# Order of the turns on the shared PSUM bank within a round of the fused graph-attention and expert-FFN kernel

A Trainium2 kernel in raw Bass, reviewed for correctness before it was run.

## The reference

~~~python
import numpy as np
import jax
import jax.numpy as jnp
def _softmax(x, axis=-1):
    return jax.nn.softmax(x, axis=axis)
def _gelu(x):
    return jax.nn.gelu(x, approximate=True)
def _silu(x):
    return jax.nn.silu(x)
def _sigmoid(x):
    return jax.nn.sigmoid(x)
def _layernorm(x, axis=-1, eps=1e-05):
    m = jnp.mean(x, axis=axis, keepdims=True)
    v = jnp.var(x, axis=axis, keepdims=True)
    return (x - m) / jnp.sqrt(v + eps)
def _scatter_add(tgt, idx, src, axis=0):
    return tgt.at[idx].add(src)
def _segment_sum(src, seg, n):
    return jax.ops.segment_sum(src, seg, n)
kernel_name = 'mk_adj_ffn_d1_adj_r2_5cd2df'
def setup_inputs(seed: int=0):
    np.random.seed(seed)
    _w = jnp.asarray
    def _rec_inputs():
        import jax
        import jax.numpy as jnp
        _gk = jax.random.key(seed)
        x = -0.0005207 + 1.001 * jax.random.normal(jax.random.fold_in(_gk, 1), (8, 1024, 128), jnp.float32)
        _a = jax.random.bernoulli(jax.random.fold_in(_gk, 2), 0.015625, (1024, 1024))
        _a = jnp.logical_or(_a, jnp.swapaxes(_a, -1, -2))
        _a = jnp.logical_or(_a, jnp.eye(1024, dtype=bool))
        adj = _a.astype(jnp.int32)
        return (x, adj)
    x, adj = _rec_inputs()
    def _L0_gnn_setup():
        import jax, jax.numpy as jnp
        import numpy as np
        import math
        CHUNK = 128
        NUM_HEADS = 4
        EPS = 1e-05
        key = jax.random.key(seed)
        ks = jax.random.split(key, 12)
        B, N, F = (4, 1024, 128)
        x = jax.random.normal(ks[0], (B, N, F), dtype=jnp.float32)
        adj_matrix = jax.random.randint(ks[1], (N, N), 0, 2, dtype=jnp.int32)
        s = 1.0 / math.sqrt(F)
        Wq = jax.random.normal(ks[2], (F, F), dtype=jnp.float32) * s
        bq = jnp.zeros((F,), dtype=jnp.float32)
        Wk = jax.random.normal(ks[3], (F, F), dtype=jnp.float32) * s
        bk = jnp.zeros((F,), dtype=jnp.float32)
        Wv = jax.random.normal(ks[4], (F, F), dtype=jnp.float32) * s
        bv = jnp.zeros((F,), dtype=jnp.float32)
        Wo = jax.random.normal(ks[5], (F, F), dtype=jnp.float32) * s
        bo = jnp.zeros((F,), dtype=jnp.float32)
        gamma = jnp.ones((F,), dtype=jnp.float32)
        beta = jnp.zeros((F,), dtype=jnp.float32)
        return {'x': x, 'adj_matrix': adj_matrix, 'Wq': Wq, 'bq': bq, 'Wk': Wk, 'bk': bk, 'Wv': Wv, 'bv': bv, 'Wo': Wo, 'bo': bo, 'gamma': gamma, 'beta': beta}
    _L0_gnn_all = _L0_gnn_setup()
    _L0_gnn_in = {k: v for k, v in _L0_gnn_all.items() if k in ('Wq', 'bq', 'Wk', 'bk', 'Wv', 'bv', 'Wo', 'bo', 'gamma', 'beta')}
    del _L0_gnn_all
    def _L0_ffn_setup():
        import jax, jax.numpy as jnp
        import numpy as np
        B, S, D, E, H, K = (4, 2048, 128, 8, 256, 2)
        key = jax.random.key(seed)
        ks = jax.random.split(key, 6)
        x = jax.random.normal(ks[0], (B, S, D), jnp.float32)
        Wg = jax.random.normal(ks[1], (D, E), jnp.float32) * 0.02
        bg = jnp.zeros((E,), jnp.float32)
        W1 = jax.random.normal(ks[2], (E, D, H), jnp.float32) * 0.02
        b1 = jnp.zeros((E, H), jnp.float32)
        W2 = jax.random.normal(ks[3], (E, H, D), jnp.float32) * 0.02
        b2 = jnp.zeros((E, D), jnp.float32)
        return {'x': x, 'Wg': Wg, 'bg': bg, 'W1': W1, 'b1': b1, 'W2': W2, 'b2': b2}
    _L0_ffn_all = _L0_ffn_setup()
    _L0_ffn_in = {k: v for k, v in _L0_ffn_all.items() if k in ('Wg', 'bg', 'W1', 'b1', 'W2', 'b2')}
    del _L0_ffn_all
    return {'x': x, 'adj': adj, 'L0_gnn_Wq': _L0_gnn_in['Wq'], 'L0_gnn_bq': _L0_gnn_in['bq'], 'L0_gnn_Wk': _L0_gnn_in['Wk'], 'L0_gnn_bk': _L0_gnn_in['bk'], 'L0_gnn_Wv': _L0_gnn_in['Wv'], 'L0_gnn_bv': _L0_gnn_in['bv'], 'L0_gnn_Wo': _L0_gnn_in['Wo'], 'L0_gnn_bo': _L0_gnn_in['bo'], 'L0_gnn_gamma': _L0_gnn_in['gamma'], 'L0_gnn_beta': _L0_gnn_in['beta'], 'L0_ffn_Wg': _L0_ffn_in['Wg'], 'L0_ffn_bg': _L0_ffn_in['bg'], 'L0_ffn_W1': _L0_ffn_in['W1'], 'L0_ffn_b1': _L0_ffn_in['b1'], 'L0_ffn_W2': _L0_ffn_in['W2'], 'L0_ffn_b2': _L0_ffn_in['b2']}
def reference(x, adj, L0_gnn_Wq, L0_gnn_bq, L0_gnn_Wk, L0_gnn_bk, L0_gnn_Wv, L0_gnn_bv, L0_gnn_Wo, L0_gnn_bo, L0_gnn_gamma, L0_gnn_beta, L0_ffn_Wg, L0_ffn_bg, L0_ffn_W1, L0_ffn_b1, L0_ffn_W2, L0_ffn_b2):
    import jax
    import jax.numpy as jnp
    def _L0_gnn_ref(x, adj_matrix, Wq, bq, Wk, bk, Wv, bv, Wo, bo, gamma, beta):
        import jax, jax.numpy as jnp
        import numpy as np
        import math
        CHUNK = 128
        NUM_HEADS = 4
        EPS = 1e-05
        B, N, Fin = x.shape
        H = NUM_HEADS
        Dout = Wq.shape[0]
        Dh = Dout // H
        Nc = N // CHUNK
        q = (x @ Wq.T + bq).reshape(B, N, H, Dh).transpose(0, 2, 1, 3)
        k = (x @ Wk.T + bk).reshape(B, N, H, Dh).transpose(0, 2, 1, 3)
        v = (x @ Wv.T + bv).reshape(B, N, H, Dh).transpose(0, 2, 1, 3)
        kc = k.reshape(B, H, Nc, CHUNK, Dh)
        vc = v.reshape(B, H, Nc, CHUNK, Dh)
        scores = jnp.einsum('bhnd,bhjcd->bhnjc', q, kc) / jnp.sqrt(jnp.asarray(Dh, dtype=q.dtype))
        scores = jnp.clip(scores, -10.0, 10.0)
        mask = adj_matrix.reshape(N, Nc, CHUNK)[None, None]
        scores = jnp.where(mask == 0, jnp.asarray(-10.0, scores.dtype), scores)
        attn = jax.nn.softmax(scores, axis=-1)
        ctx = jnp.einsum('bhnjc,bhjcd->bhnd', attn, vc)
        ctx = ctx.transpose(0, 2, 1, 3).reshape(B, N, Dout)
        out = ctx @ Wo.T + bo
        out = out + x
        mu = jnp.mean(out, axis=-1, keepdims=True)
        var = jnp.mean(jnp.square(out - mu), axis=-1, keepdims=True)
        out = (out - mu) * jax.lax.rsqrt(var + EPS) * gamma + beta
        return out
    def _L0_ffn_ref(x, Wg, bg, W1, b1, W2, b2):
        import jax, jax.numpy as jnp
        import numpy as np
        B, S, D, E, H, K = (4, 2048, 128, 8, 256, 2)
        Bv, Sv, Dv = x.shape
        gate_scores = x @ Wg + bg
        _, idx = jax.lax.top_k(gate_scores, K)
        mask = jax.nn.one_hot(idx, E, dtype=x.dtype).sum(axis=-2)
        xf = x.reshape(-1, Dv)
        mf = mask.reshape(-1, E)
        h = jax.nn.gelu(jnp.einsum('td,edh->teh', xf, W1) + b1[None], approximate=False)
        y = jnp.einsum('teh,ehd->ted', h, W2) + b2[None]
        out = jnp.einsum('ted,te->td', y, mf)
        return out.reshape(Bv, Sv, Dv)
    x = x + _L0_gnn_ref(_layernorm(x, axis=-1), adj, L0_gnn_Wq, L0_gnn_bq, L0_gnn_Wk, L0_gnn_bk, L0_gnn_Wv, L0_gnn_bv, L0_gnn_Wo, L0_gnn_bo, L0_gnn_gamma, L0_gnn_beta)
    x = x + _L0_ffn_ref(_layernorm(x, axis=-1), L0_ffn_Wg, L0_ffn_bg, L0_ffn_W1, L0_ffn_b1, L0_ffn_W2, L0_ffn_b2)
    return x
_drawn_inputs = setup_inputs
def setup_inputs(seed=0):
    import zlib
    import numpy as np
    out = dict(_drawn_inputs(seed))
    spreads = {'L0_gnn_bq': (0.0, 0.1),
     'L0_gnn_bk': (0.0, 2.0),
     'L0_gnn_bv': (0.0, 0.1),
     'L0_gnn_bo': (0.0, 0.279),
     'L0_gnn_gamma': (1.0, 0.2),
     'L0_gnn_beta': (0.0, 0.1),
     'L0_ffn_bg': (0.0, 0.1),
     'L0_ffn_b1': (0.0, 0.574),
     'L0_ffn_b2': (0.0, 0.1)}
    factors = {}
    for name, (base, spread) in spreads.items():
        noise = np.random.default_rng([zlib.crc32(name.encode()), seed]).standard_normal(out[name].shape)
        drawn = base * np.exp(spread * noise) if base else spread * noise
        out[name] = jnp.asarray(drawn.astype(out[name].dtype))
    for name, factor in factors.items():
        out[name] = (out[name] * factor).astype(out[name].dtype)
    return out
~~~

## The kernel before

This version passed the check below.

Parts that the change does not touch are left out, as marked.

~~~python
from contextlib import ExitStack
import numpy as np
import concourse.bass as bass
from concourse import mybir
F32 = mybir.dt.float32
F32R = mybir.dt.float32r
BF16 = mybir.dt.bfloat16
I32 = mybir.dt.int32
U32 = mybir.dt.uint32
ALU = mybir.AluOpType
ACT = mybir.ActivationFunctionType
P = 128
BATCH, SEQ, D = 8, 1024, 128
HEADS, DH = 4, 32
EXPERTS, HIDDEN = 8, 256
BLOCK = 512
TILES = BLOCK // P
BLOCKS = BATCH * SEQ // BLOCK
CHUNKS = SEQ // P
STEPS = CHUNKS * HEADS // 2
SQUARES = BLOCK // DH
SLICES = EXPERTS * HIDDEN // P
BURST = SLICES // 2
HALF = TILES
E_RING = 4
LN_EPS = 1e-5
SCORE_SCALE = 1.0 / float(np.sqrt(DH))
P_LOW = float(np.exp(np.float32(-10.0)))
P_HIGH = float(np.exp(np.float32(10.0)))
CONTEXT_LAG, TURN_LAG = 3, 4
PART_RING = 4
BURST_BANK = (0, 1, 2, 0, 1, 2, 1, 2)
BURST_BEFORE = (None, None, None, 0, 1, 2, 4, 5)
Y_BANK = (0, 1, 0, 2) * 2
FIRST, LAST = -3, BLOCKS + 2
LOOP_FROM, LOOP_TO = 5, 12
SHARED = [(0, "xnT", 2), (1, "x2T", -2), (2, "k", 2), (3, "gate", -2), (4, "v", 2),
          (6, "q", 2), (7, "proj", -1), (9, "b2", -2)]
AT = {name: at for at, name, _ in SHARED}
OFFSET = {name: d for _, name, d in SHARED}
class Round:
    def __init__(self, i, c):
        self.i, self.c = i, c
        self.loop = not isinstance(i, int)
        self.u = None if self.loop else 2 * i + c
    def lin(self, per, add):
        return 2 * per * self.i + (per * self.c + add)
    def par(self, d=0):
        return (self.c + d) % 2
    def twos(self, d, per, add=0):
        return per * self.i + (per * ((self.c + d) // 2 + 1) + add)
    def has(self, d):
        return self.loop or 0 <= self.u + d < BLOCKS
    def has_pair(self, s, d=0):
        return self.loop or 0 <= STEPS * self.u + s + d < STEPS * BLOCKS
    def chunk(self, s, lag):
        if (s - lag) % 2 or not self.has_pair(s, -lag):
            return None
        return (0 if s >= lag else -1), (s - lag) % STEPS // 2
    def next(self):
        return Round(self.i, self.c + 1)
    def previous(self):
        return Round(self.i, self.c - 1)
    def scored_early(self, s):
        return (s == BURST and self.has(-2)) or (s == 0 and self.has(-3))
    def upto(self, step, back=0):
        def count(u):
            return sum(1 for r in range(FIRST, u + 1) for at, _, d in SHARED
                       if 0 <= r + d < BLOCKS and (r < u or at <= step))
        if not self.loop:
            return count(self.u - back)
        per = len(SHARED)
        return self.lin(per, count(LOOP_FROM) - per * LOOP_FROM - per * back)
    def shared(self, name, back=0):
        return self.upto(AT[name], back)
SPLIT_AT = ((-2, 6), (-2, 7), (-1, 5), (-1, 7))
def ln_steps(u):
    if u.loop or u.u > 1:
        return 8, 8, 8, 8
    if u.u >= 0:
        return 8, 9, 11, 13
    return 3, 3, 3, 3
def third_now(u, s):
    if not u.loop and u.u <= 2:
        return (u.u, s) == (1, 14)
    return s == 0 and u.has(-2)
def need(eng, sem, value):
    if isinstance(value, int) and value <= 0:
        return
    eng.wait_ge(sem, value)
def rounds(eng, body):
    for u in range(FIRST, LOOP_FROM):
        body(Round(u // 2, u % 2))
    with eng.Fori((LOOP_FROM - 1) // 2, LOOP_TO // 2) as i:
        body(Round(i, 1))
        body(Round(i, 2))
    for u in range(LOOP_TO + 1, LAST + 1):
        body(Round(u // 2, u % 2))
def graph_transformer_layer(nc, x, adjT, wqT, bq, wkT, bk, wvT, bv, woT, bo, gamma, beta,
                            wg, bg, w1, b1T, w2, b2, out):
    ctx = ExitStack()
    with ctx:
        def sb(name, shape, dt=F32):
            return ctx.enter_context(nc.sbuf_tensor(name, shape, dt))
        def sem(name):
            return ctx.enter_context(nc.semaphore(name))
        def sem2(name):
            return [sem(f"{name}_{k}") for k in range(2)]
        def by_block(ap):
            return ap.rearrange("(v t p) d -> v p t d", t=TILES, p=P)
        x_blocks = by_block(x.rearrange("b n d -> (b n) d"))
        out_blocks = by_block(out.rearrange("b n d -> (b n) d"))
        scratch = nc.dram_tensor("xn_plus_bo_scratch", (BLOCKS, P, TILES, D), F32).ap()
        q_scratch = nc.dram_tensor("q_scratch", (2, P, BLOCK), F32).ap()
        k_scratch = nc.dram_tensor("k_scratch", (2, P, BLOCK), F32).ap()
        ident = sb("ident", [P, P])
        top = sb("top", [P, CHUNKS, SEQ])
        top_i = top[:].bitcast(I32)
        w_hi = sb("w_hi", [P, 4, D], F32R)
        w_lo = sb("w_lo", [P, 4, D], F32R)
        wg_hi_lo = sb("wg_hi_lo", [P, 2, EXPERTS], F32R)
        w1_hi = sb("w1_hi", [P, SLICES * P], F32R)
        w1_lo = sb("w1_lo", [P, SLICES * P], F32R)
        w2_sb = sb("w2_sb", [P, SLICES, D])
        b2_parts = [sb(f"b2_part{k}", [P, TILES * D], BF16) for k in range(3)]
        b1_sb = sb("b1_sb", [P, SLICES])
        bq_sb = sb("bq_sb", [P, 1])
        bk_sb = sb("bk_sb", [P, 1])
        rows = sb("rows", [P, 4, D])
        bv_row, bo_row, gamma_row, beta_row = (rows[:, k:k + 1, :].to_broadcast([P, TILES, D]) for k in range(4))
        bg_row = sb("bg_row", [P, 1, EXPERTS])
        expert_no = sb("expert_no", [P, 1, EXPERTS])
        minus_half = sb("minus_half", [P, TILES])
        k_stack = sb("k_stack", [P, HEADS, SEQ], F32R)
        q_stack = [sb(f"q_stack{k}", [P, HEADS, BLOCK], F32R) for k in range(2)]
        v_sb = sb("v_sb", [P, CHUNKS, D])
        one_column = sb("one_column", [P, 2, DH])
        probs = sb("probs", [P, E_RING, 2, BLOCK])
        ctx_part = sb("ctx_part", [P, PART_RING, SQUARES, DH])
        z_part = sb("z_part", [P, SQUARES, DH])
        z_inv = sb("z_inv", [P, 2, SQUARES, 1])
        ctx_sum = sb("ctx_sum", [P, 2, SQUARES, DH])
        x_in = sb("x_in", [P, TILES, D])
        xn = sb("xn", [P, TILES, D])
        xnbo = sb("xnbo", [P, TILES, D])
        xnT_hi = sb("xnT_hi", [P, BLOCK], F32R)
        xnT_lo = sb("xnT_lo", [P, BLOCK], F32R)
        q_hi = sb("q_hi", [P, BLOCK], F32R)
        q_lo = sb("q_lo", [P, BLOCK], F32R)
        k_hi = [sb(f"k_hi{k}", [P, BLOCK], F32R) for k in range(2)]
        k_lo = [sb(f"k_lo{k}", [P, BLOCK], F32R) for k in range(2)]
        v_new = [sb(f"v_new{k}", [P, HALF, D]) for k in range(2)]
        ctxT = sb("ctxT", [P, BLOCK])
        ctxT_hi = sb("ctxT_hi", [P, BLOCK], F32R)
        ctxT_lo = sb("ctxT_lo", [P, BLOCK], F32R)
        x_post = sb("x_post", [P, TILES, D])
        xnbo_post = sb("xnbo_post", [P, TILES, D])
        res = sb("res", [P, TILES, D])
        x2 = sb("x2", [P, TILES, D])
        xn2 = sb("xn2", [P, TILES, D])
        xn2T_hi = sb("xn2T_hi", [P, BLOCK], F32R)
        xn2T_lo = sb("xn2T_lo", [P, BLOCK], F32R)
        gates = sb("gates", [P, TILES, EXPERTS])
        best = sb("best", [P, TILES, 8])
        best_at = sb("best_at", [P, TILES, 8], U32)
        is_second = sb("is_second", [P, TILES, EXPERTS])
        gate_lo = sb("gate_lo", [P, TILES, EXPERTS])
        chosen = sb("chosen", [P, 2, TILES, EXPERTS])
        chosen_turn = sb("chosen_turn", [P, TILES * EXPERTS])
        chosenT = sb("chosenT", [P, TILES * EXPERTS], BF16)
        hidden = sb("hidden", [P, BURST, BLOCK])
        y_part = sb("y_part", [P, 2, TILES, D])
        y_sum = sb("y_sum", [P, 2, TILES, D])
        primed = sb("primed", [P, 1])
        def bank(name):
            return ctx.enter_context(nc.psum_tensor(name, [P, BLOCK], F32))
        scores_ps = [bank(f"scores_ps{k}") for k in range(2)]
        ctx_ps = bank("ctx_ps")
        z_ps = bank("z_ps")
        y_ps = bank("y_ps")
        shared_ps = bank("shared_ps")
        hidden_ps = [bank("hidden_ps0"), bank("hidden_ps1"), shared_ps]
        expert_ps = [hidden_ps[0], hidden_ps[1], y_ps]
        proj_loaded = sem("proj_loaded")
        rows_loaded = sem("rows_loaded")
        experts_loaded = sem("experts_loaded")
        adj_loaded = sem("adj_loaded")
        zeroed = sem("zeroed")
        passed = sem("passed")
        pool_consts = sem("pool_consts")
        split_hi = sem("split_hi")
        weights_split = sem("weights_split")
        top_raw = sem("top_raw")
        top_ready = sem("top_ready")
        score_ready = sem("score_ready")
        exp_done = sem("exp_done")
        probs_ready = sem("probs_ready")
        ctx_ready = sem("ctx_ready")
        ctx_turned = sem("ctx_turned")
        z_turned = sem("z_turned")
        z_inverted = sem("z_inverted")
        ctx_scaled = sem("ctx_scaled")
        ctx_added = sem("ctx_added")
        ctxT_ready = sem("ctxT_ready")
        ctxT_split = sem("ctxT_split")
        shared_filled = sem("shared_filled")
        shared_drained = sem("shared_drained")
        hi_ready = {n: sem(f"hi_ready_{n}") for n in ("xnT", "q", "k", "ctxT", "x2T")}
        x_loaded = sem("x_loaded")
        post_loaded = sem2("post_loaded")
        xnbo_stored = sem2("xnbo_stored")
        q_saved = sem("q_saved")
        k_saved = sem("k_saved")
        q_copied = sem("q_copied")
        k_copied = sem2("k_copied")
        v_copied = sem2("v_copied")
        y_stored = sem2("y_stored")
        ln = {}
        for n in ("first", "second", "third"):
            ln[n] = dict(stats=sb(f"ln_stats_{n}", [P, TILES, 6]), mv=sb(f"ln_mv_{n}", [P, TILES, 2]),
                         rstd=sb(f"ln_rstd_{n}", [P, TILES]), s_stats=sem(f"ln_stats_ready_{n}"),
                         s_mv=sem(f"ln_mv_ready_{n}"), s_eps=sem(f"ln_eps_added_{n}"),
                         s_rstd=sem(f"ln_rstd_ready_{n}"), s_out=sem(f"ln_out_ready_{n}"))
        xnbo_ready = sem("xnbo_ready")
        x_beta_ready = sem("x_beta_ready")
        res_ready = sem("res_ready")
        res_scaled = sem("res_scaled")
        x2_ready = sem("x2_ready")
        gate_lo_ready = sem("gate_lo_ready")
        best_ready = sem("best_ready")
        best_at_ready = sem("best_at_ready")
        ranks_ready = sem("ranks_ready")
        chosen_ready = sem("chosen_ready")
        turn_ready = sem("turn_ready")
        chosen_turned = sem("chosen_turned")
        b2_zeroed = sem("b2_zeroed")
        b2_loaded = sem("b2_loaded")
        b2_split = sem("b2_split")
# ... lines 239 to 251 left out
        W_Q, W_K, W_V, W_O = range(4)
        KEYS = HALF * P
        block = ctx.enter_context(nc.Block())
        @block.sync
        def _(sp):
# ... lines 257 to 304 left out
            def load_b2():
                sp.wait_ge(b2_zeroed, 1)
                for g in range(P // DH):
                    for t in range(TILES):
                        at = DH * g + EXPERTS * t
                        sp.dma_start(b2_stage[at:at + EXPERTS, t * D:(t + 1) * D], b2).then_inc(b2_loaded, 16)
            def body(u):
                copy = u.has(1) and (u.loop or u.u >= 1)
# ... lines 313 to 346 left out
        def _(pe):
            def fill(name, u, emit):
                (need_apart if name == "b2" else need)(pe, shared_drained, u.shared(name) + (-1))
                if name in ("xnT", "x2T") and u.has(-3):
                    need(pe, hidden_ready, u.lin(SLICES, -2 * SLICES))
                if name == "b2":
                    need_apart(pe, hidden_ready, u.lin(SLICES, BURST - 2 * SLICES))
                emit().then_inc(shared_filled, 1)
# ... lines 355 to 362 left out
            def shared_use(name, u):
                if name == "xnT":
                    need(pe, ln["first"]["s_out"], u.lin(1, 3))
                    fill(name, u, lambda: transposes(xn))
# ... lines 367 to 371 left out
                elif name == "v":
# ... lines 373 to 378 left out
                    fill(name, u, emit)
                elif name == "proj":
                    need(pe, ctxT_split, u.lin(1, 0))
                    def emit():
# ... lines 383 to 387 left out
                    fill(name, u, emit)
                elif name == "x2T":
                    need(pe, ln["third"]["s_out"], u.lin(1, -1))
                    fill(name, u, lambda: transposes(xn2))
                elif name == "gate":
                    def emit():
                        for t in range(TILES):
# ... lines 395 to 400 left out
                    fill(name, u, emit)
                elif name == "b2":
                    need_apart(pe, chosen_turned, u.lin(1, -1))
                    need(pe, b2_split, 3)
# ... lines 405 to 475 left out
            def body(u):
                for s in range(STEPS):
# ... lines 478 to 487 left out
                    if before_burst(u, s):
                        of, at = (u, BURST) if s < BURST else (u.next(), 0)
                        if of.has_pair(at):
                            both_scores(of, at)
                    for at, name, d in SHARED:
                        if at == s and u.has(d):
                            shared_use(name, u)
# ... lines 495 to 499 left out
        def _(act):
# ... lines 501 to 538 left out
            def body(u):
                for s in range(STEPS):
# ... lines 541 to 553 left out
                    if s == 5 and u.has(-1):
                        if u.has(-2):
                            need(act, shared_filled, u.shared("proj", back=1))
                        need(act, ctxT_ready, u.lin(1, 0))
                        nc.scalar.activation(ctxT_hi[:], ctxT[:], ACT.Copy).then_inc(hi_ready["ctxT"], 1)
                    for at, name, d in SHARED:
                        if at != s or not u.has(d):
                            continue
                        b = u.par(d)
                        if name == "xnT":
                            hi_part(u, name, xnT_hi[:], [(shared_filled, u.shared("q", back=1) if u.has(1) else 0)])
                        elif name == "q":
                            hi_part(u, name, q_hi[:], [(q_copied, u.lin(64, 64 * d))], bq_sb[:, 0:1])
                        elif name == "k":
                            hi_part(u, name, k_hi[b][:], [(k_copied[b], u.twos(d - 2, 64))], bk_sb[:, 0:1])
                        elif name == "x2T":
                            hi_part(u, name, xn2T_hi[:], [(hidden_pre, u.lin(SLICES, -2 * SLICES))])
                    if s in (BURST - 1, STEPS - 1) and u.has(-2):
# ... lines 572 to 574 left out
        def _(dve):
# ... lines 576 to 637 left out
            def drain(u, name):
                ps3 = shared_ps[:].rearrange("p (t d) -> p t d", t=TILES)
                if name == "xnT":
                    lo_part(u, name, xnT_lo[:], xnT_hi[:])
                elif name == "q":
# ... lines 643 to 646 left out
                elif name == "v":
# ... lines 648 to 650 left out
                    dve.tensor_tensor(v_new[b][:], ps3, bv_row, ALU.add).then_inc(shared_drained, 1)
                elif name == "proj":
                    filled(u, name)
                    need(dve, post_loaded[u.par(-1)], u.twos(-1, 32))
                    need(dve, x2_ready, u.lin(1, -1))
                    dve.tensor_tensor(res[:], ps3, xnbo_post[:], ALU.add).then_inc(shared_drained, 1)
                elif name == "x2T":
                    lo_part(u, name, xn2T_lo[:], xn2T_hi[:])
                elif name == "gate":
                    filled(u, name)
                    n = u.lin(1, -1)
# ... lines 662 to 683 left out
                    if u.has(-3):
                        need(dve, shared_filled, u.shared("b2", back=1))
                    dve.transpose(chosen_turn[:], c.rearrange("p t e -> p (t e)")).then_inc(turn_ready, 1)
                    dve.wait_ge(turn_ready, n)
                    dve.tensor_copy(chosenT[:], chosen_turn[:]).then_inc(chosen_turned, 1)
                elif name == "b2":
                    filled(u, name)
                    need(dve, y_stored[u.par(-2)], u.twos(-4, 16))
# ... lines 692 to 696 left out
            def body(u):
                for s in range(STEPS):
# ... lines 699 to 714 left out
                    if u.has_pair(s, -1):
                        probabilities(u, s)
                    for at, name, d in SHARED:
                        if at == s - 1 and u.has(d):
                            drain(u, name)
# ... lines 720 to 735 left out
                    if third_now(u, s):
                        n = u.lin(1, -1 if s == 0 else 0)
                        need(dve, x2_ready, n)
                        statistics(ln["third"], x2, n)
                        need(dve, shared_filled, u.shared("x2T", back=1) if u.has(-3) else 0)
                        normalise(ln["third"], xn2, x2, n)
                    at = ln_steps(u)
                    if s == at[0] and u.has(-1):
                        dve.wait_ge(shared_drained, u.shared("proj"))
                        statistics(ln["second"], res, u.lin(1, 0))
                    if s == at[1] and u.has(3):
# ... lines 747 to 750 left out
                    if s == at[3] and u.has(3):
                        need(dve, shared_filled, u.shared("xnT") if u.has(2) else 0)
                        need(dve, xnbo_ready, u.lin(1, 3))
                        normalise(ln["first"], xn, x_in, u.lin(1, 4))
            rounds(dve, body)
        @block.gpsimd
        def _(pool):
# ... lines 758 to 792 left out
            def add_expert(u, e, back):
                need(pool, y_masked, u.lin(EXPERTS, e + 1 - back * EXPERTS))
                need(pool, y_added, u.lin(EXPERTS, e - back * EXPERTS))
                if e == 0:
                    need(pool, shared_drained, u.shared("b2"))
                dst = y_sum[:, u.par(-back), :, :]
                nc.gpsimd.tensor_tensor(dst, dst, y_part[:, e % 2, :, :], ALU.add).then_inc(y_added, 1)
            def body(u):
                for s in range(STEPS):
# ... lines 802 to 823 left out
                    if s == 12 and u.has(-1):
                        need(pool, res_scaled, u.lin(1, 0))
                        need(pool, x_beta_ready, u.lin(1, 0))
                        if u.has(-2):
                            need(pool, shared_drained, u.shared("b2"))
                        nc.gpsimd.tensor_tensor(x2[:], res[:], x_post[:], ALU.add).then_inc(x2_ready, 1)
                    if s == 13 and u.has(3):
# ... lines 831 to 834 left out
def kernel(x, adj, L0_gnn_Wq, L0_gnn_bq, L0_gnn_Wk, L0_gnn_bk, L0_gnn_Wv, L0_gnn_bv, L0_gnn_Wo, L0_gnn_bo,
# ... lines 836 to 838 left out
    laid = dict(x=x, adjT=np.asarray(adj).T, wqT=np.asarray(L0_gnn_Wq).T, bq=L0_gnn_bq,
                wkT=np.asarray(L0_gnn_Wk).T, bk=L0_gnn_bk, wvT=np.asarray(L0_gnn_Wv).T, bv=L0_gnn_bv,
                woT=np.asarray(L0_gnn_Wo).T, bo=L0_gnn_bo, gamma=L0_gnn_gamma, beta=L0_gnn_beta,
                wg=L0_ffn_Wg, bg=L0_ffn_bg, w1=L0_ffn_W1,
                b1T=np.asarray(L0_ffn_b1).reshape(SLICES, P).T, w2=L0_ffn_W2, b2=L0_ffn_b2)
    nc = bacc.Bacc("TRN2", target_bir_lowering=False, num_devices=1)
    arrays, args = {}, []
    for name, value in laid.items():
        a = np.ascontiguousarray(value)
        arrays[f"in_{name}"] = a
        args.append(nc.dram_tensor(f"in_{name}", a.shape, mybir.dt.from_np(a.dtype), kind="ExternalInput").ap())
    out = nc.dram_tensor("out", (BATCH, SEQ, D), F32, kind="ExternalOutput").ap()
# ... lines 851 to 854 left out
~~~

## The change

One PSUM bank, `shared_ps`, is used in turn by the layer-norm transposes, the Q/K/V projections, the output projection, the gate scores and the product of the chosen-expert mask with `b2`. The `SHARED` table gives each user its step in the 16-step round. The change moves the `b2` product from step 9 to step 5, soon after the gate that yields its mask, so that the expert sum can be seeded earlier and the second half of the round has less bank traffic. The semaphore targets are derived from the table by `upto`, so the counts follow the new order by themselves.

~~~diff
--- before.py
+++ after.py
@@ -33,10 +33,10 @@
 BURST_BEFORE = (None, None, None, 0, 1, 2, 4, 5)
 Y_BANK = (0, 1, 0, 2) * 2
 FIRST, LAST = -3, BLOCKS + 2
 LOOP_FROM, LOOP_TO = 5, 12
-SHARED = [(0, "xnT", 2), (1, "x2T", -2), (2, "k", 2), (3, "gate", -2), (4, "v", 2),
-          (6, "q", 2), (7, "proj", -1), (9, "b2", -2)]
+SHARED = [(0, "xnT", 2), (1, "x2T", -2), (2, "k", 2), (3, "gate", -2), (4, "v", 2), (5, "b2", -2),
+          (6, "q", 2), (7, "proj", -1)]
 AT = {name: at for at, name, _ in SHARED}
 OFFSET = {name: d for _, name, d in SHARED}
 class Round:
     def __init__(self, i, c):
~~~

## The check

The check is the build for the chip, then a run in the instruction-level simulator with its race detector on. The run must end, and the outputs must be finite and agree with the reference within bounds. The ways it can end:

A. it passes
B. a data race: two accesses to the same memory (SBUF, PSUM or DRAM) that nothing orders, a PSUM bank conflict among them
C. a semaphore race: a wait that different increments can meet, or an increment or clear that is not ordered with a wait and can change what the wait sees
D. deadlock or hang: instructions wait on each other for ever, whether the build finds the cycle, the simulator stops, or the run times out
E. NaN or inf turns up in an output or on the way
F. wrong values: finite, but they differ from the reference by more than the check allows
G. a read of memory that was never written or still holds another tile's data, or an access out of bounds
H. the build refuses the kernel: no space, an operand or instruction that the hardware rules do not allow, or a check of the builder such as low-precision accumulation
I. the chip stops the program with an error

## The review, before the run

Only `SHARED` changes. PE, ACT and DVE read it for their order of work, and `upto` reads it for `shared_filled` and `shared_drained` counts. Waits written by hand against other semaphores do not move with it.

**Shared bank counts.** The list is still sorted by step, and `upto` counts by `at <= step`. The first round with `b2` is u=2 (`u.has(-2)`).
- Rounds -2 to 1 contribute 16 fills of xnT, k, v and q, plus one proj at u=1, which makes 17.
- In round 2, xnT, x2T, k, gate, v and b2 bring `u.shared("b2")` to 23.
- The fill therefore waits for 22 drains, the last being v's, which DVE does at its step 5. This wait is reachable.

**Mask.** `need_apart(pe, chosen_turned, u.lin(1,-1))` asks for 1 at u=2. DVE turns the mask while draining the gate at its step 4, and PE filled the gate at step 3. This wait is reachable, and `b2_split` is setup work.

**Readers of the b2 result.** `add_expert` on GpSimd and the x2 write at step 12 both wait for `shared_drained` at `u.shared("b2")`, which follows the table. DVE's drain moves to step 6 and waits on an older `y_stored`. Both are safe.

**The place that deserves the least trust** is the other wait in `fill`:
`need_apart(pe, hidden_ready, u.lin(SLICES, BURST - 2 * SLICES))`.

`lin` is `per*u + add`, so the target is 16(u-2)+8. The sibling wait for xnT and x2T, `u.lin(SLICES, -2 * SLICES)`, is 16(u-2), meaning every hidden slice of blocks up to u-3. The b2 target therefore means eight slices of block u-2, which is the first burst of this same round.

It exists because `hidden_ps[2]` is `shared_ps`. `BURST_BANK = (0, 1, 2, 0, 1, 2, 1, 2)` puts slices 2, 5 and 7 of a burst there, so the old b2 fill, after the burst, had to wait until ACT had read them.

When does that burst run? ACT has `if s in (BURST - 1, STEPS - 1) and u.has(-2):`, which is steps 7 and 15. PE's `before_burst` scores step `BURST` early, and `scored_early` agrees, which places PE's burst at step 7 as well. At step 9 the wait looked back at step 7. At step 5 it looks forward.

At u=2 the wait is for 8, and no hidden slice has yet been made. `need` drops only targets of zero or less, so the wait stays.
- PE is an in-order stream. It stands at step 5 before it issues q at step 6, proj at step 7 or the burst.
- ACT cannot supply the eight increments, because it needs PE's burst matmuls.
- Even if PE's omitted burst code sat earlier, ACT would reach step 7 only after its step 6 `hi_part` for q. That reads the q fill, which PE issues after b2.

The cycle is PE b2 → `hidden_ready` 8 → ACT step 7 → PE steps 6 and 7 → PE b2. DVE, GpSimd and the DMA queues then stall behind it. No other engine gelus hidden slices.

**Could something else show first?** Rounds -3 to 1 contain no b2, so their instructions and counts are unchanged. In round 2, steps 0 to 4 on PE are the same too. No new access to the bank happens before the blocked wait, so there is no new race or wrong value to report earlier. Shapes, dtypes, memory use and numerics are untouched.

Had the wait been lowered to 16(u-2), step 5 might have been legal, since the bank is then free of hidden slices. The change does not touch that line.

Chances: A 3%, B 2%, C 1%, D 92%, E 0%, F 1%, G 0%, H 1%, I 0%.

Forecast: D

## The result

The version deadlocked.

~~~text
DeadlockException: Deadlock detected!
simulate(): machine quiescent with 7 timeline(s) still parked — deadlock:
  core 0 I-1098: parked on SemWait { wait: SyncWait { sync_type: semaphore, id: 175, ant_name: Some("hidden_ready"), wait_mode: sem_ge_imm, wait_value: Some(8), wait_reg: None }, receive_overhead_ns: 12 }
  core 0 I-236: parked on SemWait { wait: SyncWait { sync_type: semaphore, id: 158, ant_name: Some("xnbo_ready"), wait_mode: sem_ge_imm, wait_value: Some(6), wait_reg: None }, receive_overhead_ns: 0 }
  core 0 I-4966: parked on SemWait { wait: SyncWait { sync_type: semaphore, id: 111, ant_name: Some("score_ready"), wait_mode: sem_ge_imm, wait_value: Some(77), wait_reg: None }, receive_overhead_ns: 4 }
  core 0 I-7508: parked on SemWait { wait: SyncWait { sync_type: semaphore, id: 122, ant_name: Some("shared_filled"), wait_mode: sem_ge_imm, wait_value: Some(23), wait_reg: None }, receive_overhead_ns: 7 }
  core 0 I-7510: parked on DeviceAcquire { device: Engine { engine: DVE, component: WAIT_STAGE }, role: OTHER, parts: DeviceParts { mask: 65535, mode: 0 } }
  core 0 I-9184: parked on SemWait { wait: SyncWait { sync_type: semaphore, id: 117, ant_name: Some("z_inverted"), wait_mode: sem_ge_imm, wait_value: Some(9), wait_reg: None }, receive_overhead_ns: 35 }
  core 0 I-9186: parked on DeviceAcquire { device: Engine { engine: Pool, component: WAIT_STAGE }, role: OTHER, parts: DeviceParts { mask: 65535, mode: 0 } }
  Core 0: PE waits for ACT, ACT waits for PE.
  The program has branches, so an instruction said to be still to come may never run.
  Core 0: PE is stuck at I-1098 (EventSemaphore, just before kernel.py:409): hidden_ready (Sem175) is 0 and must be >= 8. ACT I-4985 (Activation, kernel.py:515) would add 1, but comes 13 instructions after I-4966, where ACT is stuck; 159 more instructions would add to it.
  Core 0: ACT is stuck at I-4966 (EventSemaphore, just before kernel.py:537): score_ready (Sem111) is 76 and must be >= 77. PE I-1112 (Matmult, kernel.py:422) would add 1, but comes 13 instructions after I-1098, where PE is stuck; 243 more instructions would add to it.
  Core 0: PL is stuck at I-9184 (TensorTensor, kernel.py:781): z_inverted (Sem117) is 8 and must be >= 9. DVE I-7515 (Reciprocal, kernel.py:637) would add 1, but comes 5 instructions after I-7508, where DVE is stuck; 31 more instructions would add to it.
[cut]
~~~

## The repair

A later version passed the same check. Against the failing version:

~~~diff
--- before.py
+++ after.py
@@ -28,20 +28,20 @@
 P_LOW = float(np.exp(np.float32(-10.0)))
 P_HIGH = float(np.exp(np.float32(10.0)))
 CONTEXT_LAG, TURN_LAG = 3, 4
 PART_RING = 4
 BURST_BANK = (0, 1, 2, 0, 1, 2, 1, 2)
 BURST_BEFORE = (None, None, None, 0, 1, 2, 4, 5)
 Y_BANK = (0, 1, 0, 2) * 2
 FIRST, LAST = -3, BLOCKS + 2
 LOOP_FROM, LOOP_TO = 5, 12
-SHARED = [(0, "xnT", 2), (1, "x2T", -2), (2, "k", 2), (3, "gate", -2), (4, "v", 2), (5, "b2", -2),
-          (6, "q", 2), (7, "proj", -1)]
+SHARED = [(0, "xnT", 2), (1, "x2T", -2), (3, "gate", -2), (4, "k", 2), (5, "v", 2),
+          (6, "q", 2), (7, "proj", -1), (9, "b2", -2)]
 AT = {name: at for at, name, _ in SHARED}
 OFFSET = {name: d for _, name, d in SHARED}
 class Round:
     def __init__(self, i, c):
         self.i, self.c = i, c
         self.loop = not isinstance(i, int)
         self.u = None if self.loop else 2 * i + c
     def lin(self, per, add):
         return 2 * per * self.i + (per * self.c + add)
~~~

## Why

**The lines.** The change puts `(5, "b2", -2)` into `SHARED`. `fill` keeps this wait for b2:

`need_apart(pe, hidden_ready, u.lin(SLICES, BURST - 2 * SLICES))`

With SLICES 16 and BURST 8, the target in round u is 16(u-2)+8. At u=2, the first round with `u.has(-2)`, it is 8, which means the whole first hidden burst of that same round. The wait protects `shared_ps`, which is also `hidden_ps[2]`. ACT runs the bursts at `if s in (BURST - 1, STEPS - 1) and u.has(-2):`, which is steps 7 and 15. At step 9 the wait looked back at step 7. At step 5 it looks forward. `upto` re-derives only the shared-bank counts and leaves this target alone.

**Code order.**
- On PE, the b2 wait (I-1098) stands at step 5, before I-1112, the next matmul that adds to `score_ready`.
- On ACT, the wait for `score_ready` 77 (I-4966) stands before I-4985, which adds to `hidden_ready`.

PE waits at I-1098 for I-4985. ACT cannot reach I-4985, because at I-4966 it waits for I-1112, which PE has not issued.

**The numbers agree.**
- `hidden_ready` is 0, and I-4985 plus "159 more instructions" makes 160. That is 16 slices in each of ten code bodies that hold hidden work: rounds 2 to 4, two loop bodies and rounds 13 to 17. Nothing had been added before.
- `score_ready` has 76 done and 1 + 243 to come, 320 in all. That is two for each of 16 steps in ten bodies with scores: rounds 0 to 4, two loop bodies and rounds 13 to 15. So 76 is 38 pairs: 32 in rounds 0 and 1, then steps 0 to 5 of round 2. Value 77 is the first score of step 6.
- DVE waits for `shared_filled` 23. Seventeen fills come before round 2, and b2 is the sixth in it, so DVE waits for the blocked b2 fill.
- GpSimd waits for `z_inverted` 9, which DVE would add five instructions after its own stop.

**The repair.** Returning b2 to `(9, "b2", -2)` removes the fault. At step 9 PE has already issued the step-7 burst, so ACT can make the eight increments without any later PE instruction. This is a cure: the wait stays and still keeps b2 off the bank until the slices there have been read.

Moving gate ahead of k, k from step 2 to 4 and v from 4 to 5 has nothing to do with the deadlock. The version before the change passed with k at 2, gate at 3, v at 4 and b2 at 9. It differs from the failing one only in b2's place.

**Not settled.** Keeping b2 at step 5 with the target lowered to 16(u-2), as xnT and x2T use, might also be legal. It is not run. It would require the first burst to wait for b2's drain before writing `shared_ps`, and PE's burst code is among the lines left out.

## On a chip

On a chip this would hang as well: PE and ACT each wait on a semaphore that only a later instruction of the other raises, and the Trainium skill's "Debugging Trainium Hangs" lists unsatisfiable semaphore waits as a cause of kernel hangs. The tensor engine's reorder window would not rescue it, because it pulls only weight loads ahead while matmuls stay in program order ("TensorE: Matmul & The Clock Gate"). This was not run on a chip.

## The review in hindsight

The forecast was right. The deciding step was to turn the hand-written target into a number for the first round that uses it, and to set it against the step where its producer runs: "At step 9 the wait looked back at step 7. At step 5 it looks forward." The tool printed the same value, 8, with the semaphore at 0. The count of 23 for the b2 fill was also right, and DVE was parked on it.

The review did not name ACT's first stop. It gave "its step 6 `hi_part` for q" as something ACT must pass before step 7, which is true. ACT was parked earlier, on `score_ready` 77, the first score of step 6, which PE also issues after the b2 fill. Counting two scores per step from round 0 gives 76 after step 5 of round 2. `both_scores` and the step structure hint at this, though the lines with the increments are left out. The cycle and its cause are unchanged.

## What to carry to other kernels

When a schedule table is reordered, separate the wait targets derived from the table from those written by hand against other semaphores. For each hand-written one, work out the value in the first trip that uses it, and check that every increment it needs can be made without a later instruction of the waiting engine. A buffer shared under two names, as `shared_ps` and `hidden_ps[2]` are here, can carry such a wait, and moving its user ahead of the producer's place can turn a backward wait into a cycle.
